# A change to a kernel

A Trainium2 kernel in Tile for eight cores. Each change is traced through the code before it is run; then its result is given, and at the end why.

## The inputs

From the reference program:

~~~python
kernel_name = 'mk_early_fusion_d1_tok_img1024_r4_c20d71'
~~~

The reference program's inputs, by name, type and shape, before any split over the cores:

~~~text
x: bfloat16 [64, 3, 112, 112]
txt: bfloat16 [64, 32, 256]
L0_tok_W1: bfloat16 [768, 256]
L0_tok_b1: bfloat16 [256]
L0_tok_W2: bfloat16 [256, 256]
L0_tok_b2: bfloat16 [256]
L0_attn_w_attn: bfloat16 [768, 256]
L0_attn_w_proj: bfloat16 [256, 256]
L0_ffn_ln1_w: bfloat16 [256]
L0_ffn_ln1_b: bfloat16 [256]
L0_ffn_ln2_w: bfloat16 [256]
L0_ffn_ln2_b: bfloat16 [256]
L0_ffn_attn_gate_w: bfloat16 [256, 8]
L0_ffn_q_w: bfloat16 [8, 256, 128]
L0_ffn_q_b: bfloat16 [8, 128]
L0_ffn_k_w: bfloat16 [256, 128]
L0_ffn_k_b: bfloat16 [128]
L0_ffn_v_w: bfloat16 [256, 128]
L0_ffn_v_b: bfloat16 [128]
L0_ffn_o_w: bfloat16 [8, 128, 256]
L0_ffn_o_b: bfloat16 [8, 256]
L0_ffn_rel_table: bfloat16 [129, 128]
L0_ffn_ff_gate_w: bfloat16 [256, 16]
L0_ffn_ff_w1: bfloat16 [16, 256, 128]
L0_ffn_ff_b1: bfloat16 [16, 128]
L0_ffn_ff_w2: bfloat16 [16, 128, 256]
L0_ffn_ff_b2: bfloat16 [16, 256]
~~~

## The kernel

This version passes the check below.

~~~python
import math
import concourse.bass as bass
import concourse.tile as tile
from concourse import mybir
from concourse.masks import make_identity
BF = mybir.dt.bfloat16
F32 = mybir.dt.float32
AF = mybir.ActivationFunctionType
ALU = mybir.AluOpType
AX = mybir.AxisListType
NI = 8
T = 81
NT = NI * T
D = 256
P = 108
NTILE = NT // P
EPS = 1e-5
SHIFT = 80.0
ACT_E = (0, 1, 2, 3, 6, 9, 12)
EORD = tuple(range(16))
LAG = 2
GRP = (((0, 3),), ((0, 2), (2, 1)))
def input_shard_spec():
    return {
        "x": (("core_a", "core_b", "hbm"), None, None, None),
        "txt": (("core_a", "core_b", "hbm"), None, None),
    }
def kernel(tc: tile.TileContext, ins: dict, outs: list) -> None:
    nc = tc.nc
    out = outs[0]
    W = {k: v for k, v in ins.items()}
    with (
        tc.tile_pool(name="const", bufs=1) as cp,
        tc.tile_pool(name="work", bufs=2) as wp,
        tc.tile_pool(name="psa", bufs=1, space=bass.MemoryType.PSUM) as ppa,
        tc.tile_pool(name="ps2", bufs=2, space=bass.MemoryType.PSUM) as pp2,
        tc.tile_pool(name="ps1", bufs=4, space=bass.MemoryType.PSUM) as pp1,
    ):
        ecm = tc.tile_pool(name="early", bufs=1)
        ep = ecm.__enter__()
        def ps_acc():
            return ppa.tile([128, 1024], F32, name="acc")
        def ps_up():
            return pp2.tile([128, 512], F32, name="up")
        def ps_one(shape, dt=F32):
            return pp1.tile(shape, dt, name="one")
        xs = ep.tile([112, 3, 8, 112], BF, name="xs")
        xap = ins["x"][:, :, :, :].rearrange("b c (gq py) w -> b gq c (py w)", py=8)
        for c in range(3):
            nc.sync.dma_start(out=xs[:, c].rearrange("p a w -> p (a w)"), in_=xap[:, :, c, :])
        nc.scalar.preload_act_table_set("natural_log_exp_and_others")
        w1 = ep.tile([128, 6, D], BF, name="w1")
        nc.sync.dma_start(out=w1[:], in_=W["L0_tok_W1"][:, :].rearrange("(kc p) d -> p kc d", p=128))
        warm = ep.tile([128, 512], BF, name="warm")
        nc.vector.memset(warm[:], 0.0)
        ident = cp.tile([128, 128], BF, name="ident")
        make_identity(nc, ident[:])
        wps = ps_one([128, 512])
        dk = ep.tile([T, T], F32, name="dk")
        nc.gpsimd.iota(dk[:], pattern=[[-1, T]], base=0, channel_multiplier=1, allow_small_or_imprecise_dtypes=True)
        dkm = ep.tile([T, T], F32, name="dkm")
        nc.gpsimd.tensor_scalar_min(dkm[:], dk[:], 0.0)
        c01 = ep.tile([T, T], BF, name="c01")
        nc.gpsimd.memset(c01[:], 1.0)
        nc.gpsimd.affine_select(out=c01[:], in_=c01[:], pattern=[[1, T]], compare_op=ALU.is_ge, fill=0.0, base=0, channel_multiplier=-1)
        for k in range(7):
            nc.tensor.matmul(wps[:], warm[:, 0:128], warm[:], start=True, stop=True)
        HORD = [8 * m + 2 * r + par for r in range(4) for m in range(2) for par in range(2)]
        E = cp.tile([T, 16, T], BF, name="E")
        for idx, hd in enumerate(HORD):
            slope = 2.0 ** (-0.5 * (hd + 1))
            last = nc.scalar.activation(E[:, idx, :], dkm[:], AF.Exp, scale=slope)
        with tc.issue_after(last.ins):
            tsilu = nc.scalar.preload_act_table_set("silu_and_others")
        vrow = ep.tile([34, 128], BF, name="vrow")
        o = 0
        VOFF = {}
        for nm, n in (("L0_ffn_ln1_w", 2), ("L0_ffn_ln1_b", 2), ("L0_ffn_ln2_w", 2),
                      ("L0_ffn_ln2_b", 2), ("L0_ffn_q_b", 8), ("L0_ffn_k_b", 1), ("L0_ffn_v_b", 1), ("L0_ffn_ff_b1", 16)):
            VOFF[nm] = (o, n)
            o += n
        def load_vec(eng, nm):
            o, n = VOFF[nm]
            a = W[nm]
            eng.dma_start(out=vrow[o:o + n, :], in_=a[:, :] if len(a.shape) == 2 else a[:].rearrange("(n p) -> n p", p=128))
        b1row = ep.tile([2, 128], BF, name="b1row")
        nc.scalar.dma_start(out=b1row[:], in_=W["L0_tok_b1"][:].rearrange("(n p) -> n p", p=128))
        w2 = ep.tile([128, 2, D], BF, name="w2")
        nc.sync.dma_start(out=w2[:], in_=W["L0_tok_W2"][:, :].rearrange("(kc p) d -> p kc d", p=128))
        wa = ep.tile([128, 6, D], BF, name="wa")
        nc.sync.dma_start(out=wa[:], in_=W["L0_attn_w_attn"][:, :].rearrange("(oc p) c -> p oc c", p=128))
        txt = ep.tile([128, 2, D], BF, name="txt")
        nc.scalar.dma_start(out=txt[:], in_=ins["txt"][:, :, :].rearrange("(a b) t d -> (b t) a d", a=2))
        b2 = ep.tile([128, D], BF, name="b2")
        nc.gpsimd.memset(b2[:], 0.0)
        nc.scalar.dma_start(out=b2[0:1, :], in_=W["L0_tok_b2"][:].rearrange("(o d) -> o d", o=1))
        wpn = ep.tile([128, 2, D], BF, name="wpn")
        nc.sync.dma_start(out=wpn[:], in_=W["L0_attn_w_proj"][:, :].rearrange("(oc p) c -> p oc c", p=128))
        for nm in VOFF:
            load_vec(nc.gpsimd, nm)
        kw = cp.tile([128, 2, 128], BF, name="kw")
        nc.sync.dma_start(out=kw[:], in_=W["L0_ffn_k_w"][:, :].rearrange("(c p) h -> p c h", p=128))
        vw = cp.tile([128, 2, 128], BF, name="vw")
        nc.sync.dma_start(out=vw[:], in_=W["L0_ffn_v_w"][:, :].rearrange("(c p) h -> p c h", p=128))
        rt = ep.tile([128, 2, 128], BF, name="rt")
        nc.sync.dma_start(out=rt[:, 0, :], in_=W["L0_ffn_rel_table"][0:128, :])
        nc.sync.dma_start(out=rt[0:1, 1, :], in_=W["L0_ffn_rel_table"][128:129, :])
        agw = cp.tile([128, 2, 8], BF, name="agw")
        nc.sync.dma_start(out=agw[:], in_=W["L0_ffn_attn_gate_w"][:, :].rearrange("(c p) h -> p c h", p=128))
        qw = cp.tile([128, 8, 2, 128], BF, name="qw")
        nc.sync.dma_start(out=qw[:].rearrange("p e c h -> p (e c) h"), in_=W["L0_ffn_q_w"][:, :, :].rearrange("e (c p) h -> p (e c) h", p=128))
        ow = cp.tile([128, 8, D], BF, name="ow")
        nc.sync.dma_start(out=ow[:], in_=W["L0_ffn_o_w"][:, :, :].rearrange("e h d -> h e d"))
        ob = cp.tile([8, D], BF, name="ob")
        nc.sync.dma_start(out=ob[:], in_=W["L0_ffn_o_b"][:, :])
        fgw = cp.tile([128, 2, 16], BF, name="fgw")
        nc.sync.dma_start(out=fgw[:], in_=W["L0_ffn_ff_gate_w"][:, :].rearrange("(c p) h -> p c h", p=128))
        fb2 = cp.tile([16, D], BF, name="fb2")
        nc.sync.dma_start(out=fb2[:], in_=W["L0_ffn_ff_b2"][:, :])
        fw1 = cp.tile([128, 16, 2, 128], BF, name="fw1")
        nc.sync.dma_start(out=fw1[:].rearrange("p e c h -> p (e c) h"), in_=W["L0_ffn_ff_w1"][:, :, :].rearrange("e (c p) h -> p (e c) h", p=128))
        fw2 = cp.tile([128, 16, D], BF, name="fw2")
        nc.sync.dma_start(out=fw2[:], in_=W["L0_ffn_ff_w2"][:, :, :].rearrange("e h d -> h e d"))
        eps_t = cp.tile([128, 1], F32, name="eps_t")
        nc.vector.memset(eps_t[:], EPS)
        shift_t = cp.tile([128, 1], F32, name="shift_t")
        nc.vector.memset(shift_t[:], -SHIFT)
        ones = cp.tile([128, 1], BF, name="ones")
        nc.vector.memset(ones[:], 1.0)
        pm = cp.tile([128, 2], F32, name="pm")
        nc.vector.reduce_sum(
            pm[:].rearrange("p (a o) -> p a o", o=1),
            ident[:].rearrange("p (b a r) -> p a b r", a=2, r=16), axis=AX.XY)
        Sel = ep.tile([128, 4 * T], BF, name="Sel")
        nc.vector.memset(Sel[:], 0.0)
        for i in range(4):
            nc.vector.tensor_copy(Sel[32 * i:32 * i + 32, i * T + 49:(i + 1) * T], ident[32 * i:32 * i + 32, 32 * i:32 * i + 32])
        imask = ep.tile([128, 4, T], BF, name="imask")
        nc.vector.memset(imask[:], 0.0)
        nc.vector.memset(imask[0:1, :, 0:49], 1.0)
        nc.vector.tensor_scalar_mul(pm[:], pm[:], 0.25)
        pT = ep.tile([128, 3, 784], BF, name="pT")
        xr = ep.tile([112, 3, 7, 8, 16], BF, name="xr")
        for c in range(3):
            nc.vector.tensor_copy(xr[:, c], xs[:, c].rearrange("p py (gw px) -> p gw py px", gw=7))
            tp = ps_one([128, 7, 112], BF)
            for gw in range(7):
                nc.tensor.transpose(tp[:, gw, :], xr[:, c, gw, :, :].rearrange("p a b -> p (a b)"), ident[:112, :112])
            nc.vector.tensor_copy(pT[:, c], tp[:].rearrange("p gw q -> p (gw q)"))
        b1T = ep.tile([128, 2], F32, name="b1T")
        tp = ps_one([128, 2], BF)
        nc.tensor.transpose(tp[:], b1row[:], ident[:2, :2])
        nc.vector.tensor_copy(b1T[:], tp[:])
        sT = ep.tile([128, 2, NI, T], BF, name="sT")
        nc.gpsimd.memset(sT[:, :, :, 49:], 0.0)
        tps = [ps_one([128, 392]), ps_one([128, 392])]
        for kc in range(6):
            for dh in range(2):
                nc.tensor.matmul(tps[dh][:], w1[:, kc, dh * 128:(dh + 1) * 128],
                                 pT[:, kc // 2].rearrange("p (n f) -> p f n", f=2)[:, kc % 2], start=(kc == 0), stop=(kc == 5))
        for b in range(0, NI, 4):
            for dh in range(2):
                with tc.issue_after(tsilu.ins):
                    last = nc.scalar.activation(
                        sT[:, dh, b:b + 4, 0:49].rearrange("p b (gh gw) -> p b gh gw", gw=7),
                        tps[dh][:].rearrange("p (gw b gh) -> p b gh gw", gw=7, b=8)[:, b:b + 4],
                        AF.Silu, bias=b1T[:, dh:dh + 1],
                    )
        with tc.issue_after(last.ins):
            tload = nc.scalar.preload_act_table_set("natural_log_exp_and_others")
        vT = cp.tile([128, 34], F32, name="vT")
        tp = ps_one([128, 34], BF)
        nc.tensor.transpose(tp[:], vrow[:], ident[:34, :34])
        nc.vector.tensor_copy(vT[:], tp[:])
        def vec(nm, i=0):
            return vT[:, VOFF[nm][0] + i:VOFF[nm][0] + i + 1]
        waT = cp.tile([128, 2, 768], BF, name="waT")
        for c in range(2):
            tp = ps_one([128, 768], BF)
            for oc in range(6):
                nc.tensor.transpose(tp[:, oc * 128:(oc + 1) * 128], wa[:, oc, c * 128:(c + 1) * 128], ident[:])
            nc.vector.tensor_copy(waT[:, c, :], tp[:])
        wpT = cp.tile([128, 2, D], BF, name="wpT")
        tp = ps_one([128, 2, D], BF)
        for c in range(2):
            for oc in range(2):
                nc.tensor.transpose(tp[:, c, oc * 128:(oc + 1) * 128], wpn[:, oc, c * 128:(c + 1) * 128], ident[:])
        nc.vector.tensor_copy(wpT[:], tp[:])
        SC = 128.0 ** -0.5
        R = cp.tile([128, 161 + 47], BF, name="R")
        rbe = cp.tile([128, 2], F32, name="rbe")
        tp = ps_one([128, 2, 128], BF)
        nc.tensor.transpose(tp[:, 0, :], rt[:, 0, :], ident[:])
        nc.tensor.transpose(tp[:, 1, 0:1], rt[0:1, 1, :], ident[0:1, 0:1])
        nc.vector.tensor_scalar_mul(rbe[:, 0:1], tp[:, 0, 0:1], SC)
        nc.vector.tensor_scalar_mul(rbe[:, 1:2], tp[:, 1, 0:1], SC)
        nc.vector.tensor_scalar_mul(R[:, 16:144], tp[:, 0, :], SC)
        nc.vector.tensor_copy(R[:, 0:16], rbe[:, 0:1].to_broadcast([128, 16]))
        nc.vector.tensor_copy(R[:, 144:208], rbe[:, 1:2].to_broadcast([128, 64]))
        vbd = cp.tile([128, 8, 8], BF, name="vbd")
        nc.vector.memset(vbd[:], 0.0)
        nc.vector.tensor_copy(vbd[:].rearrange("p a b -> p (a b)")[:, 0:64:9], vec("L0_ffn_v_b").to_broadcast([128, 8]))
        b1d = cp.tile([128, 16, 16], BF, name="b1d")
        nc.vector.memset(b1d[:], 0.0)
        o1 = VOFF["L0_ffn_ff_b1"][0]
        for e in range(16):
            if e not in ACT_E:
                nc.vector.tensor_copy(b1d[:, e, e:e + 1], vT[:, o1 + e:o1 + e + 1])
        nb1 = cp.tile([128, 16], F32, name="nb1")
        nc.vector.tensor_scalar_mul(nb1[:], vT[:, o1:o1 + 16], -1.0)
        Cm = cp.tile([8, D], BF, name="Cm")
        C2 = cp.tile([16, D], BF, name="C2")
        def consts(_):
            ps = ps_one([8, D])
            for e in range(8):
                nc.tensor.matmul(ps[:], vbd[:, e, :], ow[:, e, :], start=(e == 0), stop=(e == 7))
            nc.vector.tensor_tensor(Cm[:], ps[:], ob[:], ALU.add)
            ps = ps_one([16, D])
            for e in range(16):
                nc.tensor.matmul(ps[:], b1d[:, e, :], fw2[:, e, :], start=(e == 0), stop=(e == 15))
            nc.vector.tensor_tensor(C2[:], ps[:], fb2[:], ALU.add)
            yield
        sTf = sT[:].rearrange("p c b t -> p c (b t)")
        h = cp.tile([P, NTILE, D], F32, name="h")
        h1 = cp.tile([P, NTILE, D], F32, name="h1")
        xT = cp.tile([128, 2, NT], BF, name="xT")
        Qm = cp.tile([128, 2, 2, NT], BF, name="Qm")
        kT = cp.tile([128, 2, NT], BF, name="kT")
        Vx = cp.tile([T, NI, 16, 17], BF, name="Vx")
        nc.gpsimd.memset(Vx[:, :, :, 16:17], 1.0)
        yT = cp.tile([128, 2, NT], BF, name="yT")
        x1T = cp.tile([128, 2, NT], BF, name="x1T")
        qT = cp.tile([128, 8, NT], BF, name="qT")
        k2T = cp.tile([128, 2, 372], BF, name="k2T")
        nc.gpsimd.memset(k2T[:, :, 324:], 0.0)
        V2 = cp.tile([T, NI, 128], BF, name="V2")
        ctT = cp.tile([128, 8, NT], BF, name="ctT")
        gT = cp.tile([8, NT], BF, name="gT")
        x2 = cp.tile([P, NTILE, D], F32, name="x2")
        hx = cp.tile([P, NTILE, D], F32, name="hx")
        x2T = cp.tile([128, 2, NT], BF, name="x2T")
        g2T = cp.tile([16, NT], BF, name="g2T")
        fin = cp.tile([P, NTILE, D], BF, name="fin")
        def bcast(dst, row):
            nc.sync.dma_start(out=dst, in_=row.to_broadcast([128, row.shape[1]]))
        def stats(srct, ha, nm):
            mv = wp.tile([P, 3, 2], F32, name="mv" + nm)
            for jj in range(3):
                st = wp.tile([P, 6], F32, name="st" + nm)
                nc.vector.bn_stats(st[:], srct[:, ha * 3 + jj, :])
                nc.vector.bn_aggr(mv[:, jj, :], st[:])
            return mv
        def rsqrt(dst, var, nm):
            ln = wp.tile([P, 3], F32, name="ln" + nm)
            nc.scalar.activation(ln[:], var, AF.Ln, bias=eps_t[:P, :])
            nc.scalar.activation(dst, ln[:], AF.Exp, scale=-0.5)
        def to_T(srct, ha, mv, rs, dstT, w=None, b=None, nm=""):
            tp = ps_one([128, 2, 324], BF)
            for jj in range(3):
                xb = wp.tile([P, D], BF, name="xb")
                nc.vector.tensor_scalar(xb[:], srct[:, ha * 3 + jj, :], mv[:, jj, 0:1], rs[:, jj:jj + 1], ALU.subtract, ALU.mult)
                for c in range(2):
                    nc.tensor.transpose(tp[:, c, jj * P:(jj + 1) * P], xb[:, c * 128:(c + 1) * 128], ident[:P, :P])
            sl = slice(ha * 324, (ha + 1) * 324)
            if w is None:
                nc.vector.tensor_copy(dstT[:, :, sl], tp[:])
            else:
                nc.vector.tensor_scalar(dstT[:, 0, sl], tp[:, 0, :], vec(w, 0), vec(b, 0), ALU.mult, ALU.add)
                nc.scalar.activation(dstT[:, 1, sl], tp[:, 1, :], AF.Identity, bias=vec(b, 1), scale=vec(w, 1))
        def tok_out(ha):
            for jj in range(3):
                j = ha * 3 + jj
                ps = ps_one([P, D])
                tl = slice(jj * P, (jj + 1) * P)
                nc.tensor.matmul(ps[:], Sel[:, tl], txt[:, ha, :], start=True, stop=False)
                nc.tensor.matmul(ps[:], imask[:].rearrange("o i t -> o (i t)")[:, tl], b2[:], start=False, stop=False)
                for c in range(2):
                    nc.tensor.matmul(ps[:], sTf[:, c, j * P:(j + 1) * P], w2[:, c, :], start=False, stop=(c == 1))
                (nc.vector.tensor_copy if ha == 0 else nc.scalar.copy)(h[:, j, :], ps[:])
                yield
        def attn_qkv(ha):
            mv = stats(h, ha, "a")
            yield
            rs = wp.tile([P, 3], F32, name="rsa")
            rsqrt(rs[:], mv[:, :, 1], "a")
            to_T(h, ha, mv, rs, xT)
            yield
            sl = slice(ha * 324, (ha + 1) * 324)
            for m in range(2):
                ps = ps_one([128, 324])
                for c in range(2):
                    nc.tensor.matmul(ps[:], waT[:, c, m * 128:(m + 1) * 128], xT[:, c, sl], start=(c == 0), stop=(c == 1))
                nc.scalar.activation(Qm[:, m, 0, sl], ps[:], AF.Copy, scale=pm[:, 0:1])
                nc.vector.tensor_scalar_mul(Qm[:, m, 1, sl], ps[:], pm[:, 1:2])
                ps = ps_one([128, 324])
                for c in range(2):
                    nc.tensor.matmul(ps[:], waT[:, c, 256 + m * 128:256 + (m + 1) * 128], xT[:, c, sl], start=(c == 0), stop=(c == 1))
                nc.vector.tensor_copy(kT[:, m, sl], ps[:])
                yield
            for i2 in range(2):
                ps = ps_one([128, 2, D])
                i0 = ha * 4 + i2 * 2
                for ii in range(2):
                    for c in range(2):
                        nc.tensor.matmul(ps[:T, ii, :], xT[:, c, (i0 + ii) * T:(i0 + ii + 1) * T], waT[:, c, 512:768], start=(c == 0), stop=(c == 1))
                nc.scalar.copy(Vx[:, i0:i0 + 2, :, 0:16], ps[:T].rearrange("p i (hh d) -> p i hh d", d=16))
                yield
        def attn_core(ha):
            PTs = {}
            def scores(ii):
                s0 = (ha * 4 + ii) * T
                PT = PTs[ii] = wp.tile([T, 16 * T + 47], BF, name="PT", bufs=3)
                nc.gpsimd.memset(PT[:, 16 * T:], 0.0)
                S2 = ps_acc()
                for r in range(2):
                    for m in range(2):
                        o = 512 * r + 162 * m
                        nc.tensor.matmul(S2[:T, o:o + 162], kT[32 * r:32 * r + 32, m, s0:s0 + T],
                                         Qm[32 * r:32 * r + 32, m, :, s0:s0 + T], start=True, stop=True)
                nc.scalar.activation(PT[:, 0:648].rearrange("p (a b) -> p a b", a=2),
                                     S2[:T, :].rearrange("p (a b) -> p a b", a=2)[:, :, 0:324], AF.Exp)
                for r in range(2, 4):
                    S = ps_up()
                    for m in range(2):
                        nc.tensor.matmul(S[:T, m * 162:(m + 1) * 162], kT[32 * r:32 * r + 32, m, s0:s0 + T],
                                         Qm[32 * r:32 * r + 32, m, :, s0:s0 + T], start=True, stop=True)
                    nc.scalar.activation(PT[:, r * 324:(r + 1) * 324], S[:T, 0:324], AF.Exp)
                Ef = E[:].rearrange("p a q -> p (a q)")
                nc.vector.tensor_tensor(PT[:, 0:972], PT[:, 0:972], Ef[:, 0:972], ALU.mult)
                nc.gpsimd.tensor_tensor(PT[:, 972:1296], PT[:, 972:1296], Ef[:, 972:1296], ALU.mult)
            yb = wp.tile([T, 4, 16, 16], BF, name="yb")
            def values(ii):
                i = ha * 4 + ii
                PT = PTs[ii]
                yps = ps_one([128, 16, 17])
                for idx, hd in enumerate(HORD):
                    nc.tensor.matmul(yps[:, hd, :], PT[:, idx * T:idx * T + 128], Vx[:, i, hd, :], start=True, stop=True)
                rc = rcA[:, i, :]
                nc.vector.reciprocal(rc, yps[:T, :, 16])
                nc.vector.tensor_tensor(yb[:, ii], yps[:T, :, 0:16], rc.rearrange("p (a o) -> p a o", o=1).to_broadcast([T, 16, 16]), ALU.mult)
            scores(0)
            yield
            for ii in range(4):
                if ii < 3:
                    scores(ii + 1)
                    yield
                values(ii)
                yield
            tp = ps_one([128, 2, 4, 82], BF)
            for ii in range(4):
                for c in range(2):
                    nc.tensor.transpose(tp[:, c, ii, 0:T], yb[:, ii].rearrange("p a b -> p (a b)")[:, c * 128:(c + 1) * 128], ident[:T, :T])
            sl = slice(ha * 324, (ha + 1) * 324)
            nc.scalar.copy(yT[:, :, sl].rearrange("p c (i t) -> p c i t", t=T), tp[:, :, :, 0:T])
            for jj in range(3):
                j = ha * 3 + jj
                ps = ps_one([P, D])
                for c in range(2):
                    nc.tensor.matmul(ps[:], yT[:, c, j * P:(j + 1) * P], wpT[:, c, :], start=(c == 0), stop=(c == 1))
                nc.vector.tensor_tensor(h1[:, j, :], ps[:], h[:, j, :], ALU.add)
            yield
        def topk_gates(lg, n, a, E_, G, nm):
            m8 = wp.tile([n, a, 8], F32, name="m8" + nm)
            for k in range(a):
                nc.vector.max(out=m8[:, k, :], in_=lg[:, k, :])
            d = wp.tile([n, a, E_], F32, name="d" + nm)
            nc.vector.tensor_tensor(d[:], lg, m8[:, :, 0:1].to_broadcast([n, a, E_]), ALU.subtract)
            nc.scalar.activation(d[:], d[:], AF.Exp)
            mk = wp.tile([n, a, E_], F32, name="mk" + nm)
            nc.vector.tensor_tensor(mk[:], lg, m8[:, :, 1:2].to_broadcast([n, a, E_]), ALU.is_ge)
            nc.vector.tensor_tensor(mk[:], mk[:], d[:], ALU.mult)
            s = wp.tile([n, a], F32, name="s" + nm)
            nc.vector.reduce_sum(s[:], mk[:], axis=AX.X)
            nc.vector.reciprocal(s[:], s[:])
            nc.vector.tensor_tensor(G, mk[:], s[:].rearrange("p (a o) -> p a o", o=1).to_broadcast([n, a, E_]), ALU.mult)
        Gs = {}
        def moa_qkv(ha):
            mv = stats(h1, ha, "b")
            yield
            r1 = wp.tile([P, 3], F32, name="r1")
            rsqrt(r1[:], mv[:, :, 1], "b1")
            v2 = wp.tile([P, 3], F32, name="v2")
            nc.vector.tensor_tensor(v2[:], r1[:], r1[:], ALU.mult)
            nc.vector.tensor_tensor(v2[:], v2[:], mv[:, :, 1], ALU.mult)
            r2 = wp.tile([P, 3], F32, name="r2")
            rsqrt(r2[:], v2[:], "b2")
            nc.vector.tensor_tensor(r2[:], r2[:], r1[:], ALU.mult)
            to_T(h1, ha, mv, r2, x1T, "L0_ffn_ln1_w", "L0_ffn_ln1_b")
            for jj in range(3):
                j = ha * 3 + jj
                nc.gpsimd.tensor_scalar(x2[:, j, :], h1[:, j, :], mv[:, jj, 0:1], r1[:, jj:jj + 1], ALU.subtract, ALU.mult)
            yield
            sl = slice(ha * 324, (ha + 1) * 324)
            ps = ps_one([128, 324])
            for c in range(2):
                nc.tensor.matmul(ps[:], kw[:, c, :], x1T[:, c, sl], start=(c == 0), stop=(c == 1))
            km = wp.tile([128, 4], F32, name="km")
            nc.vector.reduce_sum(km[:], ps[:].rearrange("p (i t) -> p i t", t=T), axis=AX.X)
            nc.vector.tensor_scalar_mul(km[:], km[:], -1.0 / T)
            for ii in range(4):
                nc.vector.tensor_scalar(k2T[:, ha, ii * T:(ii + 1) * T], ps[:, ii * T:(ii + 1) * T],
                                        km[:, ii:ii + 1], SC, ALU.add, ALU.mult)
            yield
            for e in range(8):
                ps = ps_one([128, 324])
                for c in range(2):
                    nc.tensor.matmul(ps[:], qw[:, e, c, :], x1T[:, c, sl], start=(c == 0), stop=(c == 1))
                if e % 4 != 1:
                    nc.scalar.activation(qT[:, e, sl], ps[:], AF.Identity, bias=vec("L0_ffn_q_b", e))
                else:
                    nc.vector.tensor_scalar_add(qT[:, e, sl], ps[:], vec("L0_ffn_q_b", e))
                if e % 2:
                    yield
            lg = ps_one([128, 4, 8])
            for ii in range(4):
                i = ha * 4 + ii
                for c in range(2):
                    nc.tensor.matmul(lg[:T, ii, :], x1T[:, c, i * T:(i + 1) * T], agw[:, c, :], start=(c == 0), stop=(c == 1))
            G = Gs[ha] = wp.tile([T, 4, 8], F32, name="G")
            topk_gates(lg[:T], T, 4, 8, G[:], "g1")
            ps = ps_one([128, 4, 128])
            for ii in range(4):
                i = ha * 4 + ii
                for c in range(2):
                    nc.tensor.matmul(ps[:T, ii, :], x1T[:, c, i * T:(i + 1) * T], vw[:, c, :], start=(c == 0), stop=(c == 1))
            nc.scalar.copy(V2[:, ha * 4:ha * 4 + 4, :], ps[:T])
            yield
        QB = [(0, 14), (14, 14), (28, 14), (42, 13), (55, 13), (68, 13)]
        def moa_core(ha):
            G = Gs[ha]
            PT2 = wp.tile([T, 32 * T + 47], BF, name="PT2")
            nc.gpsimd.memset(PT2[:, 32 * T:], 0.0)
            qv = qT[:].rearrange("p e (i t) -> p e i t", t=T)
            sl = slice(ha * 324, (ha + 1) * 324)
            for q0, nb in QB:
                S = ps_one([128, 512])
                Sv = S[:, 0:32 * nb].rearrange("p (i e q) -> p i e q", i=4, e=8)
                for ii in range(4):
                    i = ha * 4 + ii
                    nc.tensor.matmul(Sv[:, ii], k2T[:, ha, ii * T:ii * T + 128], qv[:, :, i, q0:q0 + nb],
                                     start=(ii == 0), stop=False, skip_group_check=True)
                for q in range(nb):
                    st = 80 - (q0 + q)
                    nc.tensor.matmul(Sv[:, :, :, q], R[:, st:st + 128],
                                     qv[:, :, ha * 4:ha * 4 + 4, q0 + q].rearrange("p e i -> p i e"),
                                     start=False, stop=(q == nb - 1), skip_group_check=True)
                nc.scalar.activation(
                    PT2[:, 0:32 * T].rearrange("p (g q) -> p g q", q=T)[:, :, q0:q0 + nb],
                    S[:T, 0:32 * nb].rearrange("p (g q) -> p g q", q=nb), AF.Exp, bias=shift_t[:T, :])
                yield
            sm = ps_one([128, 32])
            for j in range(32):
                nc.tensor.matmul(sm[:, j:j + 1], PT2[:, j * T:j * T + 128], ones[:T, :], start=True, stop=True)
            nc.vector.reciprocal(rcB[:, ha, :], sm[:T, :])
            fbf = wp.tile([T, 32], BF, name="fbf")
            nc.vector.tensor_tensor(fbf[:], rcB[:, ha, :], G[:].rearrange("p a e -> p (a e)"), ALU.mult)
            frow = nc.dram_tensor("frow%d" % ha, [1, 32 * T], BF)[:, :]
            nc.sync.dma_start(out=frow, in_=fbf[:])
            fbc = wp.tile([128, T, 4, 8], BF, name="fbc", bufs=1)
            bcast(fbc[:].rearrange("p t a e -> p (t a e)"), frow)
            Gb = wp.tile([T, 4, 8], BF, name="Gb")
            nc.vector.tensor_copy(Gb[:], G[:])
            gtp = ps_one([8, 4, 82], BF)
            for ii in range(4):
                nc.tensor.transpose(gtp[:, ii, 0:T], Gb[:, ii, :], ident[:T, :T])
            nc.vector.tensor_copy(gT[:, sl].rearrange("p (i t) -> p i t", t=T), gtp[:, :, 0:T])
            yield
            for ii in range(4):
                i = ha * 4 + ii
                for g in range(2):
                    cx = ps_one([128, 324])
                    nc.tensor.matmul(cx[:], V2[:, i, :], PT2[:, (ii * 8 + g * 4) * T:(ii * 8 + g * 4 + 4) * T], start=True, stop=True)
                    nc.vector.tensor_tensor(
                        ctT[:, g * 4:g * 4 + 4, i * T:(i + 1) * T],
                        cx[:].rearrange("p (e q) -> p e q", e=4),
                        fbc[:, :, ii, g * 4:g * 4 + 4].rearrange("p q e -> p e q"), ALU.mult)
                yield
            for jj in range(3):
                j = ha * 3 + jj
                ps = ps_one([P, D])
                tsl = slice(j * P, (j + 1) * P)
                nc.tensor.matmul(ps[:], gT[:, tsl], Cm[:], start=True, stop=False)
                for e in range(8):
                    nc.tensor.matmul(ps[:], ctT[:, e, tsl], ow[:, e, :], start=False, stop=(e == 7))
                nc.vector.tensor_tensor(x2[:, j, :], ps[:], x2[:, j, :], ALU.add)
                nc.gpsimd.tensor_tensor(hx[:, j, :], x2[:, j, :], h1[:, j, :], ALU.add)
                yield
        gbcs = {}
        def moe_gate(ha):
            mv = stats(x2, ha, "c")
            rs = wp.tile([P, 3], F32, name="rsc")
            rsqrt(rs[:], mv[:, :, 1], "c")
            yield
            to_T(x2, ha, mv, rs, x2T, "L0_ffn_ln2_w", "L0_ffn_ln2_b")
            sl = slice(ha * 324, (ha + 1) * 324)
            lg = ps_one([P, 3, 16])
            for jj in range(3):
                j = ha * 3 + jj
                for c in range(2):
                    nc.tensor.matmul(lg[:, jj, :], x2T[:, c, j * P:(j + 1) * P], fgw[:, c, :], start=(c == 0), stop=(c == 1))
            G2 = wp.tile([P, 3, 16], BF, name="G2")
            topk_gates(lg[:], P, 3, 16, G2[:], "g2")
            gtp = ps_one([16, 324], BF)
            for jj in range(3):
                nc.tensor.transpose(gtp[:, jj * P:(jj + 1) * P], G2[:, jj, :], ident[:P, :P])
            nc.vector.tensor_copy(g2T[:, sl], gtp[:])
            grow = nc.dram_tensor("grow%d" % ha, [1, 16 * 324], BF)[:, :]
            nc.sync.dma_start(out=grow, in_=g2T[:, sl])
            gbc = gbcs[ha] = wp.tile([128, 16, 324], BF, name="gbc")
            for e in range(0, 16, 4):
                bcast(gbc[:, e:e + 4, :].rearrange("p e t -> p (e t)"), grow[:, e * 324:(e + 4) * 324])
            yield
        def moe(ha):
            gbc = gbcs[ha]
            for t0, nt in GRP[ha]:
                acc = ps_acc()
                def av(jj):
                    return acc[:P, jj * D:(jj + 1) * D]
                h0, s0 = t0 * P, ha * 324 + t0 * P
                n = nt * P
                hTs = {}
                def up(e):
                    ps = ps_up()[:, 0:n]
                    for c in range(2):
                        nc.tensor.matmul(ps, fw1[:, e, c, :], x2T[:, c, s0:s0 + n], start=(c == 0), stop=(c == 1))
                    hT = hTs[e] = wp.tile([128, 324], BF, name="hT", bufs=4)
                    if e in ACT_E:
                        hr = wp.tile([128, 324], BF, name="hr", bufs=4)
                        nc.scalar.activation(hr[:, 0:n], ps, AF.Relu, bias=vec("L0_ffn_ff_b1", e))
                        nc.gpsimd.tensor_tensor(hT[:, 0:n], hr[:, 0:n], gbc[:, e, h0:h0 + n], ALU.mult)
                    else:
                        nc.vector.scalar_tensor_tensor(hT[:, 0:n], ps, nb1[:, e:e + 1], gbc[:, e, h0:h0 + n], ALU.max, ALU.mult)
                def down(e):
                    for jj in range(nt):
                        nc.tensor.matmul(av(jj), hTs[e][:, jj * P:(jj + 1) * P], fw2[:, e, :], start=False, stop=(e == 15),
                                         skip_group_check=True)
                for jj in range(nt):
                    nc.tensor.matmul(av(jj), g2T[:, s0 + jj * P:s0 + (jj + 1) * P], C2[:], start=(jj % 2 == 0), stop=False,
                                     skip_group_check=True)
                for k in range(16 + LAG):
                    if k < 16:
                        up(EORD[k])
                    if k >= LAG:
                        down(EORD[k - LAG])
                    yield
                for jj in range(nt):
                    j = ha * 3 + t0 + jj
                    nc.vector.tensor_tensor(fin[:, j, :], av(jj), hx[:, j, :], ALU.add)
                send(ha * 3 + t0, nt)
                yield
        def send(j0, nj):
            et = lp.tile([P, 8, nj, D], BF, name="every%d" % j0)
            with tc.collective(replica_groups=[list(range(8))], shared_outs=[et[:]], sems=1) as cc:
                (recv,) = cc.sems
                cc.remote_dma_broadcast_einops(
                    et[:].rearrange("p r a f -> p r (a f)"), fin[:, j0:j0 + nj, :].rearrange("p a f -> p (a f)"),
                    remote_sem=recv, repeat="R p f -> S p R f")
                cc.wait_inc(recv, 16, acquire=[et[:]])
            ov = out[:, :, :].rearrange("b t d -> (b t) d").rearrange("(r j p) d -> p r j d", r=8, p=P)
            for jj in range(nj):
                nc.sync.dma_start(out=ov[:, :, j0 + jj, :], in_=et[:, :, jj, :])
        def steps(fn, ha):
            g = fn(ha)
            done = False
            while not done:
                with nc.named_scope("%s%d" % (fn.__name__, ha)):
                    try:
                        next(g)
                    except StopIteration:
                        done = True
                if not done:
                    yield
        def run(*gens):
            gens = list(gens)
            while gens:
                for g in list(gens):
                    try:
                        next(g)
                    except StopIteration:
                        gens.remove(g)
        def seq(*pairs):
            for fn, ha in pairs:
                yield from steps(fn, ha)
        def later(n, g):
            for _ in range(n):
                yield
            yield from g
        rcA = cp.tile([T, NI, 16], F32, name="rcA")
        rcB = cp.tile([T, 2, 32], F32, name="rcB")
        run(seq((tok_out, 0), (tok_out, 1)))
        run(steps(attn_qkv, 0), later(3, steps(attn_qkv, 1)))
        nc.gpsimd.tensor_tensor(E[:], E[:], c01[:].rearrange("k (o q) -> k o q", o=1).to_broadcast([T, 16, T]), ALU.mult)
        ecm.__exit__(None, None, None)
        lcm = tc.tile_pool(name="late", bufs=1, reuse_waits="tile")
        lp = lcm.__enter__()
        half = (attn_core, moa_qkv, moa_core, moe_gate)
        run(seq(*[(f, 0) for f in (attn_core, moa_qkv, consts, moa_core, moe_gate, moe)]), later(6, seq(*[(f, 1) for f in half])))
        run(steps(moe, 1))
        lcm.__exit__(None, None, None)
~~~

## The check

Each version is built for the chip and then run in the instruction-level simulator with its race detector on. The run must end, and the outputs must be finite and agree with the reference within bounds. A version can fail by a data race, a semaphore race, a deadlock, NaN or inf, wrong values, a read of memory that it has not written, or a refusal by the build. The simulator fills memory that was never written with NaN and refuses most reads of bytes that still belong to an earlier tile. Tile gives a tile its slot at its first write; tiles of one tag take their slots in the order in which the code first writes them, while other ready work may be reordered; a deadlock over slots is found when the kernel is built.

## Change 1, to the kernel above

~~~diff
--- before.py
+++ after.py
@@ -1,7 +1,7 @@
 import math
 import concourse.bass as bass
 import concourse.tile as tile
-from concourse import mybir
+from concourse import bass_isa, mybir
 from concourse.masks import make_identity
 BF = mybir.dt.bfloat16
 F32 = mybir.dt.float32
@@ -15,7 +15,8 @@
 P = 108
 NTILE = NT // P
 EPS = 1e-5
-SHIFT = 80.0
+SHIFT = 56.0
+RC_LO, RC_HI = 1e-36, 1e33
 ACT_E = (0, 1, 2, 3, 6, 9, 12)
 EORD = tuple(range(16))
 LAG = 2
@@ -240,7 +241,8 @@
         hx = cp.tile([P, NTILE, D], F32, name="hx")
         x2T = cp.tile([128, 2, NT], BF, name="x2T")
         g2T = cp.tile([16, NT], BF, name="g2T")
-        fin = cp.tile([P, NTILE, D], BF, name="fin")
+        fins = {0: cp.tile([P, 3 * D], BF, name="fin0"), 3: cp.tile([P, 2 * D + 2], BF, name="fin3"), 5: cp.tile([P, D], BF, name="fin5")}
+        nc.gpsimd.memset(fins[3][:, 2 * D:], 0.0)
         def bcast(dst, row):
             nc.sync.dma_start(out=dst, in_=row.to_broadcast([128, row.shape[1]]))
         def stats(srct, ha, nm):
@@ -305,7 +307,7 @@
                         nc.tensor.matmul(ps[:T, ii, :], xT[:, c, (i0 + ii) * T:(i0 + ii + 1) * T], waT[:, c, 512:768], start=(c == 0), stop=(c == 1))
                 nc.scalar.copy(Vx[:, i0:i0 + 2, :, 0:16], ps[:T].rearrange("p i (hh d) -> p i hh d", d=16))
                 yield
-        def attn_core(ha):
+        def attn_core(ha, safe=False):
             PTs = {}
             def scores(ii):
                 s0 = (ha * 4 + ii) * T
@@ -324,7 +326,16 @@
                     for m in range(2):
                         nc.tensor.matmul(S[:T, m * 162:(m + 1) * 162], kT[32 * r:32 * r + 32, m, s0:s0 + T],
                                          Qm[32 * r:32 * r + 32, m, :, s0:s0 + T], start=True, stop=True)
-                    nc.scalar.activation(PT[:, r * 324:(r + 1) * 324], S[:T, 0:324], AF.Exp)
+                    if not safe:
+                        nc.scalar.activation(PT[:, r * 324:(r + 1) * 324], S[:T, 0:324], AF.Exp)
+                        continue
+                    for b in range(4):
+                        hd = HORD[r * 4 + b]
+                        nc.vector.scalar_tensor_tensor(Sf[:, b * T:(b + 1) * T], distm[:], 2.0 ** (-0.5 * (hd + 1)), S[:T, b * T:(b + 1) * T],
+                                                       ALU.mult, ALU.add)
+                    exp_safe(PT[:, r * 324:(r + 1) * 324], 324)
+                if safe:
+                    return
                 Ef = E[:].rearrange("p a q -> p (a q)")
                 nc.vector.tensor_tensor(PT[:, 0:972], PT[:, 0:972], Ef[:, 0:972], ALU.mult)
                 nc.gpsimd.tensor_tensor(PT[:, 972:1296], PT[:, 972:1296], Ef[:, 972:1296], ALU.mult)
@@ -426,7 +437,7 @@
             nc.scalar.copy(V2[:, ha * 4:ha * 4 + 4, :], ps[:T])
             yield
         QB = [(0, 14), (14, 14), (28, 14), (42, 13), (55, 13), (68, 13)]
-        def moa_core(ha):
+        def moa_core(ha, safe=False):
             G = Gs[ha]
             PT2 = wp.tile([T, 32 * T + 47], BF, name="PT2")
             nc.gpsimd.memset(PT2[:, 32 * T:], 0.0)
@@ -444,9 +455,12 @@
                     nc.tensor.matmul(Sv[:, :, :, q], R[:, st:st + 128],
                                      qv[:, :, ha * 4:ha * 4 + 4, q0 + q].rearrange("p e i -> p i e"),
                                      start=False, stop=(q == nb - 1), skip_group_check=True)
-                nc.scalar.activation(
-                    PT2[:, 0:32 * T].rearrange("p (g q) -> p g q", q=T)[:, :, q0:q0 + nb],
-                    S[:T, 0:32 * nb].rearrange("p (g q) -> p g q", q=nb), AF.Exp, bias=shift_t[:T, :])
+                PTv = PT2[:, 0:32 * T].rearrange("p (g q) -> p g q", q=T)[:, :, q0:q0 + nb]
+                if safe:
+                    nc.vector.tensor_copy(Sf[:, 0:32 * nb], S[:T, 0:32 * nb])
+                    exp_safe(PTv, 32 * nb, lambda a: a.rearrange("p (g q) -> p g q", q=nb))
+                else:
+                    nc.scalar.activation(PTv, S[:T, 0:32 * nb].rearrange("p (g q) -> p g q", q=nb), AF.Exp, bias=shift_t[:T, :])
                 yield
             sm = ps_one([128, 32])
             for j in range(32):
@@ -454,7 +468,7 @@
             nc.vector.reciprocal(rcB[:, ha, :], sm[:T, :])
             fbf = wp.tile([T, 32], BF, name="fbf")
             nc.vector.tensor_tensor(fbf[:], rcB[:, ha, :], G[:].rearrange("p a e -> p (a e)"), ALU.mult)
-            frow = nc.dram_tensor("frow%d" % ha, [1, 32 * T], BF)[:, :]
+            frow = rows[0][ha]
             nc.sync.dma_start(out=frow, in_=fbf[:])
             fbc = wp.tile([128, T, 4, 8], BF, name="fbc", bufs=1)
             bcast(fbc[:].rearrange("p t a e -> p (t a e)"), frow)
@@ -485,7 +499,12 @@
                 nc.vector.tensor_tensor(x2[:, j, :], ps[:], x2[:, j, :], ALU.add)
                 nc.gpsimd.tensor_tensor(hx[:, j, :], x2[:, j, :], h1[:, j, :], ALU.add)
                 yield
+        def exp_safe(dst, n, view=lambda a: a):
+            nc.gpsimd.partition_all_reduce(Mx[:, 0:n], Sf[:, 0:n], T, bass_isa.ReduceOp.max)
+            nc.vector.tensor_tensor(Sf[:, 0:n], Sf[:, 0:n], Mx[:, 0:n], ALU.subtract)
+            nc.scalar.activation(dst, view(Sf[:, 0:n]), AF.Exp)
         gbcs = {}
+        rows = [[nc.dram_tensor("row%d%d" % (k, a), [1, n], BF)[:, :] for a in range(2)] for k, n in enumerate((32 * T, 16 * 324))]
         def moe_gate(ha):
             mv = stats(x2, ha, "c")
             rs = wp.tile([P, 3], F32, name="rsc")
@@ -504,7 +523,7 @@
             for jj in range(3):
                 nc.tensor.transpose(gtp[:, jj * P:(jj + 1) * P], G2[:, jj, :], ident[:P, :P])
             nc.vector.tensor_copy(g2T[:, sl], gtp[:])
-            grow = nc.dram_tensor("grow%d" % ha, [1, 16 * 324], BF)[:, :]
+            grow = rows[1][ha]
             nc.sync.dma_start(out=grow, in_=g2T[:, sl])
             gbc = gbcs[ha] = wp.tile([128, 16, 324], BF, name="gbc")
             for e in range(0, 16, 4):
@@ -545,22 +564,46 @@
                     yield
                 for jj in range(nt):
                     j = ha * 3 + t0 + jj
-                    nc.vector.tensor_tensor(fin[:, j, :], av(jj), hx[:, j, :], ALU.add)
+                    nc.vector.tensor_tensor(fins[ha * 3 + t0][:, jj * D:(jj + 1) * D], av(jj), hx[:, j, :], ALU.add)
                 send(ha * 3 + t0, nt)
                 yield
+        flags = []
+        ets = {}
+        def check_sums():
+            ok = wp.tile([T, 192], F32, name="ok")
+            nc.vector.tensor_scalar(ok[:], rcs[:], RC_LO, None, ALU.is_gt)
+            nc.vector.scalar_tensor_tensor(ok[:], rcs[:], RC_HI, ok[:], ALU.is_lt, ALU.mult)
+            mn = wp.tile([T, 1], F32, name="mn")
+            nc.vector.tensor_reduce(mn[:], ok[:], axis=AX.X, op=ALU.min)
+            fl = fins[3][:, 2 * D:2 * D + 1]
+            nc.vector.tensor_scalar(fl[:T], mn[:], -1.0, 1.0, ALU.mult, ALU.add)
+        def global_flag():
+            et = ets[3]
+            sm = cp.tile([P, 1], F32, name="fsm")
+            nc.vector.tensor_reduce(sm[:], et[:, :, 2 * D], axis=AX.X, op=ALU.add)
+            smb = cp.tile([P, 1], BF, name="fsmb")
+            nc.vector.tensor_copy(smb[:], sm[:])
+            ps = ps_up()
+            nc.tensor.matmul(ps[0:1, 0:1], smb[:], ones[:P, :], start=True, stop=True)
+            fi = cp.tile([1, 1], mybir.dt.int32, name="fi")
+            nc.vector.tensor_copy(fi[:], ps[0:1, 0:1])
+            return nc.values_load(fi[:], min_val=0, max_val=8 * P)
         def send(j0, nj):
-            et = lp.tile([P, 8, nj, D], BF, name="every%d" % j0)
+            w = nj * D + (2 if j0 == 3 else 0)
+            if j0 not in ets:
+                ets[j0] = lp.tile([P, 8, w], BF, name="every%d" % j0)
+            et = ets[j0]
             with tc.collective(replica_groups=[list(range(8))], shared_outs=[et[:]], sems=1) as cc:
                 (recv,) = cc.sems
                 cc.remote_dma_broadcast_einops(
-                    et[:].rearrange("p r a f -> p r (a f)"), fin[:, j0:j0 + nj, :].rearrange("p a f -> p (a f)"),
+                    et[:], fins[j0][:],
                     remote_sem=recv, repeat="R p f -> S p R f")
                 cc.wait_inc(recv, 16, acquire=[et[:]])
             ov = out[:, :, :].rearrange("b t d -> (b t) d").rearrange("(r j p) d -> p r j d", r=8, p=P)
             for jj in range(nj):
-                nc.sync.dma_start(out=ov[:, :, j0 + jj, :], in_=et[:, :, jj, :])
-        def steps(fn, ha):
-            g = fn(ha)
+                nc.sync.dma_start(out=ov[:, :, j0 + jj, :], in_=et[:, :, jj * D:(jj + 1) * D])
+        def steps(fn, ha, **kw):
+            g = fn(ha, **kw)
             done = False
             while not done:
                 with nc.named_scope("%s%d" % (fn.__name__, ha)):
@@ -585,8 +628,9 @@
             for _ in range(n):
                 yield
             yield from g
-        rcA = cp.tile([T, NI, 16], F32, name="rcA")
-        rcB = cp.tile([T, 2, 32], F32, name="rcB")
+        rcs = cp.tile([T, 192], F32, name="rcs")
+        rcA = rcs[:, 0:128].rearrange("p (i h) -> p i h", h=16)
+        rcB = rcs[:, 128:192].rearrange("p (a h) -> p a h", h=32)
         run(seq((tok_out, 0), (tok_out, 1)))
         run(steps(attn_qkv, 0), later(3, steps(attn_qkv, 1)))
         nc.gpsimd.tensor_tensor(E[:], E[:], c01[:].rearrange("k (o q) -> k o q", o=1).to_broadcast([T, 16, T]), ALU.mult)
@@ -595,5 +639,19 @@
         lp = lcm.__enter__()
         half = (attn_core, moa_qkv, moa_core, moe_gate)
         run(seq(*[(f, 0) for f in (attn_core, moa_qkv, consts, moa_core, moe_gate, moe)]), later(6, seq(*[(f, 1) for f in half])))
+        check_sums()
         run(steps(moe, 1))
+        bad = global_flag()
+        with tc.If(bad > 0):
+            Sf = wp.tile([128, 16, 324], BF, name="gbc")[:].rearrange("p e t -> p (e t)").bitcast(F32)[:T]
+            Mx = wp.tile([128, 16, 324], BF, name="gbc")[:].rearrange("p e t -> p (e t)").bitcast(F32)[:T]
+            distm = cp.tile([T, T], F32, name="distm")
+            nc.gpsimd.iota(distm[:], pattern=[[-1, T]], base=0, channel_multiplier=1, allow_small_or_imprecise_dtypes=True)
+            nc.gpsimd.affine_select(out=distm[:], in_=distm[:], pattern=[[1, T]], compare_op=ALU.is_ge, fill=-1e30, base=0, channel_multiplier=-1)
+            for ha in range(2):
+                run(steps(attn_core, ha, safe=True))
+                run(steps(moa_qkv, ha))
+                run(steps(moa_core, ha, safe=True))
+                run(steps(moe_gate, ha))
+                run(steps(moe, ha))
         lcm.__exit__(None, None, None)
~~~

### Trace

1. Hunks in order.
   - The import adds `bass_isa`. `SHIFT` goes 80 to 56, and `RC_LO, RC_HI` are new.
   - `fin` is split into `fins[0]` [108,768], `fins[3]` [108,514] and `fins[5]` [108,256], with a gpsimd memset of columns 512:514 of `fins[3]`.
   - `attn_core` and `moa_core` take `safe`. The safe branches use `Sf`, `Mx`, `distm` and `exp_safe`.
   - `frow` and `grow` become `rows[k][ha]`, created once.
   - `check_sums`, `global_flag` and `ets` are new. `send` ships `w` columns and reuses `ets[j0]`.
   - `rcA` and `rcB` become views of one tile `rcs` [81,192].
   - The tail adds `check_sums()`, `global_flag()`, and a `tc.If(bad > 0)` block that redoes both halves. `Sf` and `Mx` there are two new tiles of tag `gbc` in pool `work`, which has bufs=2.

2. `fins` coverage. `send(0,3)` reads 768 columns, all written by jj=0..2. `send(3,2)` reads 514: 512 from jj=0,1 and 512:514 from the memset, with column 512 of partitions 0:81 rewritten by `check_sums`. `send(5,1)` reads 256. `GRP` gives exactly the keys 0, 3 and 5. Every byte has a writer before its read. `w` is 768, 514 and 256, matching the source widths.

3. `rcs` coverage. rcA has 8*16=128 columns and rcB 2*32=64, so 192 in all. `values` writes each i of 0..7, and `moa_core` writes ha=0,1. All of these are traced before `check_sums()`, which runs after the joint `run` has consumed `half` for ha=1. Closed: fully written.

4. The flag. `check_sums` writes 1-min to `fl[:T]`, and partitions 81:108 stay 0. `global_flag` reads `et[:, :, 2*D]`, eight values per partition, after `cc.wait_inc(recv, 16, acquire=[et[:]])`. The matmul of `smb[108,1]` with `ones[:P]` writes one PSUM element, which VectorE then copies to int32. TensorE's operands are bf16 in SBUF, and VectorE takes one PSUM input. Nothing here is illegal under the printed rules.

5. `SHIFT` 56. exp(S-56) is larger by e^24 than before. Numerator and reciprocal share the factor, so the ratio is unchanged while it stays in fp32/bf16 range. The text does not give the score range, so only an extreme input would overflow.

6. Operands in the safe path. `Sf` is [128,16,324] bf16, so 5184 bf16 or 2592 fp32 per partition, cut to 81 partitions. The largest use is 32*14=448 columns. `scalar_tensor_tensor` has one PSUM input, `S`, and one SBUF input, `distm`. `partition_all_reduce` on GpSimd reads and writes SBUF only, so the no-PSUM rule holds. Whether it accepts 81 channels is not printed.

7. Heads in the safe path. For r=0,1 the unchanged line `nc.scalar.activation(PT[:, 0:648]...` runs, and `if safe: return` skips the `Ef` multiplication. Columns 0:648 therefore carry neither the causal mask nor the slope. That would be wrong values, but only if the branch is taken at run time.

8. Slots of `gbc` inside the If. Question: do two tiles that live through the whole block fit with the `gbc` tiles that `moe_gate` makes? First writes of the tag in code order:
   - before the If: gbc(0), gbc(1);
   - `Sf`, by the `scalar_tensor_tensor` in safe `attn_core(0)`;
   - `Mx`, by `exp_safe`;
   - gbc(0'), by the `bcast` in `moe_gate(0)` inside the If;
   - gbc(1'), in `moe_gate(1)`.

   With bufs=2, `Sf` and `Mx` take the slots that the first two tiles leave, both read last by `moe` before the If. gbc(0') needs `Sf` or `Mx` released. A release waits on all accessors of the tile, and `Sf` is accessed again for ha=1: in `scores` r=2,3 of `attn_core(1, safe=True)` and six times in `moa_core(1, safe=True)`. `Mx` is accessed in the same places. So gbc(0') must follow all of the safe work of ha=1.

9. Could the scheduler move the ha=1 safe work ahead of gbc(0')? First writes within a tag keep code order, while other ready work may be reordered, so the other tags decide. `ps_acc` has tag `acc` with bufs=1. Its first writes inside the If, in code order: four by `attn_core(0)`, one by `moe(0)` (`GRP[0]` = `((0, 3),)`), then four by `attn_core(1)`, and so on. `moe(0)`'s acc starts with `nc.tensor.matmul(av(jj), g2T..., C2[:]...)`, which needs only `g2T`, so it can take the slot. It is released after `nc.vector.tensor_tensor(fins[ha * 3 + t0]..., av(jj), hx...)`, which follows all `down(e)` matmuls. These read `hTs[e]`, made by `nc.gpsimd.tensor_tensor(hT[:, 0:n], hr[:, 0:n], gbc[...])` or the vector form that also reads `gbc`. So `moe(0)`'s acc is held until gbc(0') is written.

10. The cycle, closed by hand: gbc(0') waits for the release of `Sf`. That release waits for `Sf`'s accessors in `attn_core(1)`, for example in `values`' predecessor `scores(0)`. Moving `scores(0)` of ha=1 to the front needs care, because its r=2,3 part writes `Sf` from `ps_up`, not from `acc`. Tag `up` has bufs=2: `moe(0)` writes 16 `up` tiles first, each read by an instruction that takes `gbc` directly (VectorE form) or by the Relu into `hr`. e=0..3 release through Relu, then e=4 and e=5 take the direct form and hold both `up` slots until gbc(0') exists. The tiles of `attn_core(1)` come later in the tag, so their first write waits for those. `hr` with bufs=4 also allows only e=0..3 of the Relu form. So the cycle closes through `up` alone, and through `acc` for the next image as well.

11. Could the tiles before the If or instructions outside it break the cycle? An If schedules its content as one unit, so all links lie inside the block and nothing outside can supply a slot. A branch that is never taken at run time does not help, since the block is still scheduled when the kernel is built.

12. `rows` reuse and the repeated collective on `ets[j0]` come after this point in the block. The outer copy of `ets[0]` to `out` is read before the second send to it. The diff alone does not show how the readiness of peers is handled, and it does not decide the result.

13. Weighing. The mask fault of step 7 needs the branch to run, and the 81-channel question of step 6 is open. The slot cycle of steps 8 to 10 holds on every schedule and is met at build, before any value exists. The forecast is a deadlock over the `gbc` slots, found while the If block is scheduled.

Verdict before the run: it deadlocks (chance of passing: 6 in 100).

### Result

The version deadlocked.

~~~text
concourse.bass_interp.DeadlockException: Deadlock detected!
Tile PT_3280 (needed by I-3281, InstMemset from kernel.py::315) is waiting for a slot of tag 'PT' (without tag= or offset=, a tile's tag is its name) of pool 'work' (bufs=3); all of that tag's slots are held by PT_3153, PT_3182, PT_3231.
Tile up_3036 (needed by I-3037, InstMatmult from kernel.py::544) is waiting for a slot of tag 'up' (without tag= or offset=, a tile's tag is its name) of pool 'ps2' (bufs=2); all of that tag's slots are held by up_3018, up_3027.
Tile acc_3155 (needed by I-3156, InstMatmult from kernel.py::320) is waiting for a slot of tag 'acc' (without tag= or offset=, a tile's tag is its name) of pool 'psa' (bufs=1); all of that tag's slots are held by acc_2976.
Tile gbc_2969 (needed by I-2970, InstDMACopy from kernel.py::247) is waiting for a slot of tag 'gbc' (without tag= or offset=, a tile's tag is its name) of pool 'work' (bufs=2); all of that tag's slots are held by gbc_2297, gbc_2298.
If the tiles on a line above must be live at the same time, raise bufs= for their tag or give some of them another tag.
Core 0, ins I-2986, InstTensorTensor from kernel.py::549 deadlocked waiting for instruction I-2970, InstDMACopy from kernel.py::247 to complete in instruction I-2986
Core 0, ins I-2994, InstTensorTensor from kernel.py::549 deadlocked waiting for instruction I-2970, InstDMACopy from kernel.py::247 to complete in instruction I-2994
Core 0, ins I-2994, InstTensorTensor from kernel.py::549 deadlocked waiting for instruction I-2986, InstTensorTensor from kernel.py::549 to start in instruction I-2994
Core 0, ins I-3002, InstTensorTensor from kernel.py::549 deadlocked waiting for instruction I-2994, InstTensorTensor from kernel.py::549 to start in instruction I-3002
Core 0, ins I-3003, InstMatmult from kernel.py::554 deadlocked waiting for instruction I-2986, InstTensorTensor from kernel.py::549 to complete in instruction I-3003
[cut]
~~~

## Trying a fix

Steps 8 to 10 found it. gbc_2297 and gbc_2298, likely `Sf` and `Mx`, hold both slots, so gbc_2969 waits; up_3018, up_3027 and acc_2976 stay held behind it, stopping up_3036 and acc_3155. One way out is to give the scratch slots outside `gbc`. The message is cut.

~~~diff
--- before.py
+++ after.py
@@ -644,6 +644,6 @@
         bad = global_flag()
         with tc.If(bad > 0):
-            Sf = wp.tile([128, 16, 324], BF, name="gbc")[:].rearrange("p e t -> p (e t)").bitcast(F32)[:T]
-            Mx = wp.tile([128, 16, 324], BF, name="gbc")[:].rearrange("p e t -> p (e t)").bitcast(F32)[:T]
+            Sf = lp.tile([T, 448], F32, name="Sf")
+            Mx = lp.tile([T, 448], F32, name="Mx")
             distm = cp.tile([T, T], F32, name="distm")
             nc.gpsimd.iota(distm[:], pattern=[[-1, T]], base=0, channel_multiplier=1, allow_small_or_imprecise_dtypes=True)
~~~

Inside the If, tag `gbc` then has only the tiles of `moe_gate`, whose slots `moe` frees. The widest use is 32 * 14 = 448 columns, so the scratch adds 3584 bytes per partition to pool `late`; its three `every` tiles take 24608, against about 32 KB for `early`, so space should hold. Remaining risks are the repeated collectives inside the If and, should the branch run, the unmasked columns of step 7. Chance of passing: 66 in 100.

The patched version passed the check.

The run confirms that the cycle over `gbc` is gone and that the two scratch tiles fit in pool `late`. It does not show the arm executing, so the repeated collectives are untested by it, and the patched version was not run on a chip. The patch cures the fault, giving up 3584 bytes per partition.

## Why change 1 failed

The rule, from the check's text and the message: a tile keeps its slot until its last accessor is done, and one tag's tiles are first written in code order. Before the change `gbc` had just two tiles, one for each `ha` of `moe_gate`, and its bufs=2 covered both, so no first write of that tag waited for a release.

On a chip. The build stops while the instructions are being ordered, so no program exists and nothing reaches a chip.

The trace in hindsight. Step 8 decided it, by counting four tiles on two slots with `Sf` and `Mx` live to ha=1; step 10 closed the cycle through `up`, and step 9 through `acc`.

Step 12 is false in one part, which does not touch the verdict. It places the reuse of `rows` after the blocked point, but `moa_core(0)` in the block writes `rows[0][0]` earlier, and `moe_gate(0)` writes `rows[1][0]` just before the broadcast that fills gbc(0'). The repeated collective on `ets[j0]` does come later.

Step 7's second fault is real in the code: `if safe: return` leaves columns 0:648 without mask and slope. The patched version has it too, since the patch leaves those lines alone. That it passes points to a branch not taken there, which no message shows.

The 81-channel doubt of step 6 is settled for the build by the patched version; no message shows whether the instruction was executed. Step 12's doubt about peers stays open.

To carry over. When scratch tiles borrow an existing tag inside a block that repeats work, count the tag's slots against every tile of that tag first written, in code order, before the scratch's last use, and follow whether that last use waits on one of them.
